# A change to a kernel

A Trainium2 kernel in Tile. Each change is traced through the code before it is run; then its result is given, and at the end why.

## The inputs

From the reference program:

~~~python
kernel_name = 'mk_perceiver_d4_seqx_r4_ac1f24'
~~~

The reference program's inputs, by name, type and shape:

~~~text
x: float32 [16, 64, 256]
ctx_768: float32 [16, 1024, 192]
mask_BxS2_bk0: bool [16, 1024]
L0_xattn_Wq: float32 [256, 256]
L0_xattn_Wk: float32 [256, 192]
L0_xattn_Wv: float32 [256, 192]
L0_xattn_Wo: float32 [256, 256]
L0_attn_ln_w: float32 [256]
L0_attn_ln_b: float32 [256]
L0_attn_in_proj_w: float32 [1288, 256]
L0_attn_conv_w: float32 [768, 4]
L0_attn_conv_b: float32 [768]
L0_attn_dt_bias: float32 [8]
L0_attn_A_log: float32 [8]
L0_attn_D: float32 [8]
L0_attn_norm_w: float32 [512]
L0_attn_out_proj_w: float32 [256, 512]
L0_ffn_gate_w: float32 [8, 256]
L0_ffn_up_w: float32 [8, 256, 256]
L0_ffn_up_b: float32 [8, 256]
L0_ffn_down_w: float32 [8, 256, 256]
L0_ffn_down_b: float32 [8, 256]
L0_ffn_sh_up_w: float32 [256, 256]
L0_ffn_sh_up_b: float32 [256]
L0_ffn_sh_down_w: float32 [256, 256]
L0_ffn_sh_down_b: float32 [256]
L1_xattn_Wq: float32 [256, 512]
L1_xattn_Wk: float32 [192, 512]
L1_xattn_Wv: float32 [192, 512]
L1_xattn_Wo: float32 [512, 256]
L1_xattn_bo: float32 [256]
L1_attn_norm_w: float32 [256]
L1_attn_in_proj_w: float32 [1024, 256]
L1_attn_in_proj_b: float32 [1024]
L1_attn_conv_w: float32 [512, 512, 4]
L1_attn_conv_b: float32 [512]
L1_attn_out_proj_w: float32 [256, 512]
L1_attn_out_proj_b: float32 [256]
L1_attn_A_log: float32 [512, 16]
L1_attn_D_param: float32 [512]
L1_attn_dt: float32 [512]
L1_attn_B_param: float32 [512, 16]
L1_attn_C_param: float32 [512, 16]
L1_ffn_gate_w: float32 [8, 256]
L1_ffn_w1: float32 [8, 256, 1024]
L1_ffn_b1: float32 [8, 1024]
L1_ffn_w2: float32 [8, 1024, 256]
L1_ffn_b2: float32 [8, 256]
L2_xattn_Wq: float32 [256, 512]
L2_xattn_Wk: float32 [192, 512]
L2_xattn_Wv: float32 [192, 512]
L2_xattn_Wo: float32 [512, 256]
L2_xattn_bo: float32 [256]
L2_attn_in_proj_w: float32 [1024, 256]
L2_attn_conv_w: float32 [512, 1, 4]
L2_attn_conv_b: float32 [512]
L2_attn_x_proj_w: float32 [48, 512]
L2_attn_dt_proj_w: float32 [512, 16]
L2_attn_dt_proj_b: float32 [512]
L2_attn_A_log: float32 [512, 16]
L2_attn_D: float32 [512]
L2_attn_norm_w: float32 [512]
L2_attn_out_proj_w: float32 [256, 512]
L2_ffn_gate_w: float32 [8, 256]
L2_ffn_correction_bias: float32 [8]
L2_ffn_Wg: float32 [8, 256, 128]
L2_ffn_Wu: float32 [8, 256, 128]
L2_ffn_Wd: float32 [8, 128, 256]
L2_ffn_Wg_s: float32 [256, 128]
L2_ffn_Wu_s: float32 [256, 128]
L2_ffn_Wd_s: float32 [128, 256]
L3_xattn_ln_x_g: float32 [192]
L3_xattn_ln_x_b: float32 [192]
L3_xattn_ln_l_g: float32 [256]
L3_xattn_ln_l_b: float32 [256]
L3_xattn_qn_g: float32 [64]
L3_xattn_kn_g: float32 [64]
L3_xattn_Wq: float32 [256, 256]
L3_xattn_Wkv: float32 [512, 192]
L3_xattn_Wlkv: float32 [512, 256]
L3_xattn_Wo: float32 [256, 256]
L3_xattn_bo: float32 [256]
L3_attn_Wq: float32 [256, 256]
L3_attn_Wk: float32 [256, 256]
L3_attn_Wv: float32 [256, 256]
L3_attn_Wo: float32 [256, 256]
L3_ffn_wg: float32 [256, 8]
L3_ffn_w1: float32 [8, 256, 1024]
L3_ffn_b1: float32 [8, 1024]
L3_ffn_w2: float32 [8, 1024, 256]
L3_ffn_b2: float32 [8, 256]
~~~

## The kernel

This version passes the check below. Parts that the changes do not touch are left out, as marked.

~~~python
from contextlib import ExitStack
import concourse.bass as bass
import concourse.tile as tile
from concourse import bass_utils, mybir
from concourse._compat import with_exitstack
from concourse.masks import make_identity
F32 = mybir.dt.float32
U8 = mybir.dt.uint8
AF = mybir.ActivationFunctionType
ALU = mybir.AluOpType
AX = mybir.AxisListType
PSUM = bass.MemoryType.PSUM
P = 128
B, TQ, D = 16, 64, 256
N = B * TQ
NT = N // P
S, C = 1024, 192
C1 = C - P
NKC = S // P
class Table:
    def __init__(self, *entries):
        self.at, self.n = {}, 0
# ... lines 23 to 41 left out
def bc(ap, axis, n):
    ap = ap.unsqueeze(axis)
    shape = list(ap.shape)
    shape[axis] = n
    return ap.to_broadcast(shape)
class Queue:
    def __init__(self, then, engine):
        self.then, self.engine = then, engine
# ... lines 50 to 55 left out
class Net:
    def __init__(self, ctx, tc, a):
# ... lines 58 to 61 left out
        self.resid = ctx.enter_context(tc.tile_pool(name="resid", bufs=1))
        self.wpool = ctx.enter_context(tc.tile_pool(name="w", bufs=5))
        self.small = ctx.enter_context(tc.tile_pool(name="small", bufs=2))
# ... lines 65 to 85 left out
        self.rctx = self.resid.tile([P, B, NKC], F32, name="rctx")
# ... lines 87 to 123 left out
    def col(self, name, i=0, n=1, p=P):
        lo, hi = COLS.at[name]
        return self.pcol[:p, lo + i : lo + i + n]
# ... lines 127 to 131 left out
        row = pool.tile([P, D], F32, name="row")
# ... lines 133 to 144 left out
    def in_order(self, ins, engine="pe"):
# ... lines 146 to 154 left out
    def mm(self, out, lhsT, rhs, start=True, stop=True):
        self.in_order(self.nc.tensor.matmul(out, lhsT=lhsT, rhs=rhs, start=start, stop=stop))
    def tr(self, out, in_):
        self.in_order(self.nc.tensor.transpose(out, in_, self.ident))
    def copy(self, i, out, in_):
        if i % 2 == 0:
            self.nc.vector.tensor_copy(out, in_)
        else:
            self.nc.scalar.copy(out, in_)
# ... lines 164 to 169 left out
    def layernorm(self, dst, src, eps=1e-5, twice=None, then=None):
        nc = self.nc
        st = self.small.tile([P, NT, 6], F32, tag="st", name="st")
# ... lines 173 to 218 left out
        st = self.small.tile([P, NKC, 6], F32, tag="st", name="st")
# ... lines 220 to 224 left out
    def xattn_direct(self, L):
        nc, tc, a = self.nc, self.tc, self.a
        dve, act = self.queue("dve", nc.vector), self.queue("act", nc.scalar)
        H = 16
# ... lines 229 to 231 left out
        wo = self.w(a[f"{L}_Wo"].rearrange("(k p) n -> p k n", p=P), [P, 4, D], "wo")
        with ExitStack() as es:
            one = es.enter_context(tc.tile_pool(name=f"{L}one", bufs=1))
            two = es.enter_context(tc.tile_pool(name=f"{L}two", bufs=2))
            thr = es.enter_context(tc.tile_pool(name=f"{L}thr", bufs=2))
            ps_s = es.enter_context(tc.tile_pool(name=f"{L}ps_s", bufs=2, space=PSUM))
            ps_t = es.enter_context(tc.tile_pool(name=f"{L}ps_t", bufs=3, space=PSUM))
            ps_o = es.enter_context(tc.tile_pool(name=f"{L}ps_o", bufs=1, space=PSUM))
            own = one.tile([P, 2], F32, name="own")
# ... lines 241 to 281 left out
            ctxs, kTs, os_ = {}, {}, {}
            both = ps_o.tile([P, 2, 4, TQ], F32, name="o")
            def project(b, piece):
# ... lines 285 to 287 left out
                c0, c1 = ctxs[b]
# ... lines 289 to 302 left out
                else:
                    jh = piece - 2
# ... lines 305 to 309 left out
                    for i in range(2):
                        for n in range(2):
                            rows, jj = slice(n * 64, (n + 1) * 64), 2 * jh + i
# ... lines 313 to 330 left out
            def least(ps):
                nm = self.small.tile([P, 1], F32, tag="nm", name="nm", bufs=4)
                dve.tensor_reduce(nm, ps, AX.X, ALU.max, negate=True)
                return nm
            def exps(ps, nm):
                pr = thr.tile([P, S], F32, tag="pr", name="pr", bufs=4)
# ... lines 337 to 342 left out
            def transposes(dst, pr, jh, copy):
                pt = ps_t.tile([P, 512], F32, tag="t", name="pst")
                for j in range(4):
                    jj = jh * 4 + j
                    self.tr(pt[:, j * P : (j + 1) * P], pr[:, jj * P : (jj + 1) * P])
                copy(dst[:, jh * 4 : jh * 4 + 4, :], pt.rearrange("p (j q) -> p j q", q=P))
            def values(b, c, pT):
                o = both[:, b % 2]
                for j in range(NKC):
                    for h in range(4):
                        self.mm(
                            o[32 * h : 32 * h + 32, c, :],
                            vs[b % 2][:, j, 4 * c + h, :],
                            pT[:, j, h // 2, (h % 2) * TQ : (h % 2 + 1) * TQ],
                            j == 0,
                            j == NKC - 1,
                        )
            def keep(b):
                if b % 2 == 0:
                    os_[b // 2] = two.tile([P, 4, 2, TQ], F32, tag="oT", name="oT")
# ... lines 363 to 380 left out
            prs = [exps(pss[e], least(pss[e])) for e in range(2)]
# ... lines 382 to 386 left out
            for i, (b, c) in enumerate(steps):
# ... lines 388 to 392 left out
                pT = thr.tile([P, NKC, 2, P], F32, tag="pT", name="pT")
# ... lines 394 to 416 left out
                prs, last = nxt, (b, c, pT)
# ... lines 418 to 421 left out
    def xattn_folded(self, L):
        nc, tc, a = self.nc, self.tc, self.a
        dve, act = self.queue("dve", nc.vector), self.queue("act", nc.scalar)
        H, DK = 8, 64
# ... lines 426 to 428 left out
        wo = self.w(a[f"{L}_Wo"].rearrange("(k p) n -> p k n", p=P), [P, 4, D], "wo")
        G, G2 = 4, 2
        T, T2 = G * TQ, G2 * TQ
        with ExitStack() as es:
            one = es.enter_context(tc.tile_pool(name=f"{L}one", bufs=1))
            two = es.enter_context(tc.tile_pool(name=f"{L}two", bufs=2))
            thr = es.enter_context(tc.tile_pool(name=f"{L}thr", bufs=3))
            ps_s = es.enter_context(tc.tile_pool(name=f"{L}ps_s", bufs=5, space=PSUM))
            ps_t = es.enter_context(tc.tile_pool(name=f"{L}ps_t", bufs=1, space=PSUM))
            ps_o = es.enter_context(tc.tile_pool(name=f"{L}ps_o", bufs=1, space=PSUM))
            same = one.tile([P, 32], F32, name="same")
# ... lines 440 to 445 left out
            qws, qTs, ctxs, cxs, pTs, outs, ocs, oTs = ({} for _ in range(8))
# ... lines 447 to 490 left out
            def load(b):
# ... lines 492 to 500 left out
                cxs[b] = two.tile([P, NKC, C], F32, tag="cx", name="cx")
                nc.sync.dma_start(out=cxs[b], in_=a["ctxP"][b])
                pTs[b] = two.tile([P, NKC, 16, 32], F32, tag="pT", name="pT")
            def scores(b, h, between):
                if h == 0:
                    load(b)
                c0, c1 = ctxs[b]
# ... lines 508 to 528 left out
            def least(pss):
                nm = self.small.tile([P, 8], F32, tag="nm", name="nm", bufs=4)
# ... lines 531 to 543 left out
            def exps(pss, m):
                prs = [thr.tile([P, 4, 256], F32, tag="pr", name="pr", bufs=4) for _ in range(2)]
                sm = self.small.tile([P, 8], F32, tag="sm", name="sm", bufs=4)
                for i in range(8):
                    act.activation(
# ... lines 549 to 551 left out
                        bias=m[:, i : i + 1],
# ... lines 553 to 571 left out
            def values(b, js, cols=slice(0, 512)):
                if js[0] == 0 and cols.start == 0:
                    outs[b] = [ps_o.tile([P, 512], F32, tag="o0", name="o0"), None]
                for j in js:
                    pT = pTs[b][:, j].rearrange("p q x -> p (q x)")
                    self.mm(outs[b][0][:, cols], cxs[b][:, j, 0:P], pT[:, cols], j == 0, j == NKC - 1)
            def others(b, cols=slice(0, 512)):
                if cols.start == 0:
                    outs[b][1] = ps_o.tile([P, 512], F32, tag="o1", name="o1")
                for j in range(NKC):
                    rows = slice((j % 2) * 64, (j % 2 + 1) * 64)
                    pT = pTs[b][:, j].rearrange("p q x -> p (q x)")
                    self.mm(outs[b][1][rows, cols], cxs[b][:, j, P:C], pT[:, cols], j < 2, j >= NKC - 2)
            def keep(b):
                if b % G2 == 0:
                    ocs[b // G2] = one.tile([P, 2, H, T2], F32, tag="oc", name="oc")
# ... lines 588 to 590 left out
            def heads(g2):
                oc = ocs[g2]
                oT = oTs[0] = one.tile([P, 4, T2], F32, tag="oT", name="oT")
                ps = ps_t.tile([P, 4, T2], F32, tag="t", name="pso")
                for m in range(4):
                    for i in range(2):
                        for hh in range(2):
                            h = 2 * m + hh
                            self.mm(
                                ps[hh * DK : (hh + 1) * DK, m, :], wv[:, i, h * DK : (h + 1) * DK], oc[:, i, h, :], i == 0, i == 1
                            )
                act.copy(oT, ps)
# ... lines 603 to 623 left out
            for i, (b, h) in enumerate(steps):
                ahead = steps[i + 1] if i + 1 < len(steps) else None
                g, at = (i + 1) // 8, (i + 1) % 8
                prs, sm = now
# ... lines 628 to 679 left out
    def mamba2(self):
        nc, tc, a = self.nc, self.tc, self.a
        dve, act = self.queue("dve", nc.vector), self.queue("act", nc.scalar)
        L = "L0_attn"
        HD, NH, T = 64, 8, TQ
        w_in = a[f"{L}_in_proj_wT"].rearrange("(k p) n -> p k n", p=P)
        wdt = self.w(w_in[:, :, 1280:1288], [P, 2, 8], "wdt")
        wx = self.w(w_in[:, :, 512:1280], [P, 2, 768], "wx")
        wz = self.w(w_in[:, :, 0:512], [P, 2, 512], "wz")
        wo = self.w(a[f"{L}_out_proj_wT"].rearrange("(k p) n -> p k n", p=P), [P, 4, D], "wo")
        halves = [slice(0, 64), slice(64, 128)]
        with ExitStack() as es:
# ... lines 692 to 783 left out
            bias = bc(self.bcast(f"{L}_dt_bias"), 1, NT)
# ... lines 785 to 835 left out
            tile_ps = es.enter_context(tc.tile_pool(name=f"{L}ps", bufs=1, space=PSUM))
# ... lines 837 to 876 left out
            def output(t, yT):
                po = tile_ps.tile([P, 512], F32, tag="o", name="po", bufs=2)
# ... lines 879 to 897 left out
        L = "L1_attn"
# ... lines 899 to 934 left out
    def mamba_conv(self):
        nc, tc, a = self.nc, self.tc, self.a
        dve, act = self.queue("dve", nc.vector), self.queue("act", nc.scalar)
        L = "L1_attn"
        w_in = self.w(a[f"{L}_in_proj_wT"].rearrange("(k p) n -> p k n", p=P), [P, 2, 1024], "w_in")
        wc = [self.w(a[f"{L}_conv_wT"][c * P : (c + 1) * P], [P, 4, 512], f"wc{c}") for c in range(4)]
        wo = self.w(a[f"{L}_out_proj_wT"].rearrange("(k p) n -> p k n", p=P), [P, 4, D], "wo")
# ... lines 942 to 948 left out
            row = one.tile([P, D], F32, name="row")
# ... lines 950 to 1086 left out
    def out_proj(self, oT, wo, pool):
        nc = self.nc
        K = oT.shape[1]
        for t in range(NT):
            ps = pool.tile([P, 512], F32, tag="m", name="po")
            for c in range(K):
                self.mm(ps[:, :D], oT[:, c, t * P : (t + 1) * P], wo[:, c, :], c == 0, c == K - 1)
            nc.vector.tensor_tensor(self.X[:, t, :], self.X[:, t, :], ps[:, :D], ALU.add)
    def mamba1(self):
        nc, tc, a = self.nc, self.tc, self.a
        dve, act = self.queue("dve", nc.vector), self.queue("act", nc.scalar)
        L = "L2_attn"
# ... lines 1099 to 1101 left out
        wx = self.w(a[f"{L}_x_proj_wT"].rearrange("(k p) n -> p k n", p=P), [P, 4, 48], "wx")
        wdt = self.w(a[f"{L}_dt_proj_wT"], [NS, 512], "wdt")
        wo = self.w(a[f"{L}_out_proj_wT"].rearrange("(k p) n -> p k n", p=P), [P, 4, D], "wo")
        with ExitStack() as es:
            one = es.enter_context(tc.tile_pool(name=f"{L}one", bufs=1))
            dram = es.enter_context(tc.tile_pool(name=f"{L}dram", bufs=1, space=bass.MemoryType.DRAM))
            d_C = dram.tile([NS, N], F32, name="d_C")
            u = one.tile([P, 4, N], F32, name="u")
# ... lines 1110 to 1113 left out
            dl2 = one.tile([P, N], F32, name="dl2")
# ... lines 1115 to 1124 left out
            def project(c):
                ps = pss[c] = big.tile([P, N], F32, tag="b", name="psi")
# ... lines 1127 to 1135 left out
            def tap(c):
                accs[c] = two.tile([P, B, TQ], F32, tag="cacc", name="cacc")
                act.mul(accs[c].rearrange("p b t -> p (b t)"), pss[c], self.col(f"{L}_conv_w", 4 * c + 3))
            def taps(c):
                src = pss[c].rearrange("p (b t) -> p b t", t=TQ)
                for k in (2, 1, 0):
                    d = 3 - k
                    dve.scalar_tensor_tensor(
                        accs[c][:, :, d:],
                        src[:, :, : TQ - d],
                        self.col(f"{L}_conv_w", 4 * c + k),
# ... lines 1147 to 1150 left out
            def silu(c):
                act.activation(
                    u[:, c, :], accs[c].rearrange("p b t -> p (b t)"), AF.Silu, bias=self.col(f"{L}_conv_b", c)
# ... lines 1154 to 1159 left out
            xr = pone.tile([48, N], F32, name="xr")
            def low(c):
                for n in range(2):
                    cols = slice(n * 512, (n + 1) * 512)
                    self.mm(px[:48, cols], wx[:, c, :], u[:, c, cols], c == 0, c == 3)
# ... lines 1165 to 1173 left out
            for c in range(4):
                for ins in (
                    nc.gpsimd.tensor_scalar(wo[:, c, :], wo[:, c, :], self.col(f"{L}_norm_w", c), None, ALU.mult),
                    nc.gpsimd.tensor_scalar(dD[:, c, :], self.ident, self.col(f"{L}_D", c), None, ALU.mult),
# ... lines 1178 to 1191 left out
            px = big.tile([P, N], F32, tag="b", name="px")
# ... lines 1193 to 1203 left out
            dls = [xn[:, :N], xn[:, N:], dl2, self.xnT[:, 0, :]]
            es_, ws = (pone.tile([P, 4, N], F32, name=n) for n in ("es", "ws"))
            def step(c):
                ps = pss[c] = big.tile([P, N], F32, tag="b", name="psd")
                for n in range(2):
                    cols = slice(n * 512, (n + 1) * 512)
                    self.mm(ps[:, cols], wdt[:, c * P : (c + 1) * P], xr[:NS, cols])
            def exp(c):
                bias = self.col(f"{L}_dt_proj_b", c)
                act.activation(es_[:, c], pss[c], AF.Abs, bias=bias)
                act.activation(es_[:, c], es_[:, c], AF.Exp, scale=-1.0)
            def rest(c):
                bias = self.col(f"{L}_dt_proj_b", c)
                dve.tensor_scalar(dls[c], pss[c], bias, 0.0, ALU.add, ALU.max)
                dve.tensor_scalar(ws[:, c], es_[:, c], 1.0, None, ALU.add)
                dve.scalar_tensor_tensor(es_[:, c], ws[:, c], 1.0, es_[:, c], ALU.subtract, ALU.subtract)
                dve.tensor_tensor(dls[c], dls[c], es_[:, c], ALU.subtract)
# ... lines 1221 to 1256 left out
            for c in range(4):
                dve.tensor_tensor(dls[c], dls[c], ws[:, c], ALU.add)
                du = two.tile([P, N], F32, tag="du", name="du")
# ... lines 1260 to 1272 left out
            ps_b = es.enter_context(tc.tile_pool(name=f"{L}ps_b", bufs=4, space=PSUM))
            thr = es.enter_context(tc.tile_pool(name=f"{L}thr", bufs=3))
            self.set_order(True)
            dBs, dgs, cbs, hs, rss, sqs = {}, {}, {}, {}, {}, {}
            py = ps_y.tile([P, 4, 512], F32, name="py")
# ... lines 1278 to 1289 left out
            def scan(i, n):
                hf, g, c = units[i]
                ch = slice(c * P, (c + 1) * P)
                pb = ps_b.tile([P, TK], F32, tag="b", name="pb")
                for t in range(4):
                    at = pb[:, t * P : (t + 1) * P]
                    if n == 0:
                        self.tr(at, dBs[hf, g, t][:, ch])
                    else:
                        self.mm(at, duT[:, 4 * hf + t, ch], dgs[hf, g][:, t, :])
# ... lines 1300 to 1305 left out
            def add(i, n):
                hf, g, c = units[i]
                ch = slice(c * P, (c + 1) * P)
                last = g == NG - 1 and n == G - 1
                if g == 0 and n == 0:
                    for t in range(4):
                        tok = slice((4 * hf + t) * P, (4 * hf + t + 1) * P)
                        self.in_order(
                            nc.tensor.matmul(
                                py[:, t, ch],
# ... lines 1316 to 1322 left out
                for t in range(4):
                    self.in_order(
                        nc.tensor.matmul(
                            py[:, t, ch],
# ... lines 1327 to 1334 left out
                if last:
                    y = zs[:, 4 * hf : 4 * hf + 4, ch]
                    dve.tensor_tensor(y, py[:, :, ch], y, ALU.mult)
# ... lines 1338 to 1353 left out
            def output(hf, t):
                tt = 4 * hf + t
                po = ps_b.tile([P, 512], F32, tag="b", name="po")
                for c in range(4):
                    self.mm(po[:, :D], u[:, c, tt * P : (tt + 1) * P], wo[:, c, :], c == 0, c == 3)
                X = self.X[:, tt, :]
                dve.scalar_tensor_tensor(X, po[:, :D], rss[hf][:, t : t + 1], X, ALU.mult, ALU.add)
# ... lines 1361 to 1385 left out
    def rms(self, x, pool, heads, bufs=1):
        nc = self.nc
        sq = pool.tile([P, heads, 64], F32, tag="sq", name="sq", bufs=bufs)
        rn = self.small.tile([P, heads], F32, tag="rn", name="rn")
        p, j, h, _ = x.shape
# ... lines 1391 to 1393 left out
        nc.gpsimd.tensor_tensor(rn, rn, self.mhalf[:, :heads], ALU.pow)
        nc.vector.tensor_tensor(x, x, bc(rn.rearrange("p (j h) -> p j h", j=j), 3, 64), ALU.mult)
    def context_weights(self):
        nc, L = self.nc, "L3_xattn"
        self.x3 = ExitStack()
        own = self.x3.enter_context(self.tc.tile_pool(name=f"{L}ctx", bufs=1))
# ... lines 1400 to 1406 stand in the diff
            pb = pool.tile([P, 512], F32, tag="m", name="pbx")
            for k, n in enumerate((P, C1)):
                bk = own.tile([P, P], F32, name=f"bk{k}")
# ... lines 1410 to 1415 stand in the diff
            for k, n in enumerate((P, C1)):
                self.mm(pm, mean[:n], wx[:n, k, :], k == 0, k == 1)
            for k in range(2):
                nc.vector.tensor_tensor(wx[:, k, :], wx[:, k, :], pm, ALU.subtract)
        return finish
    def xattn3(self):
        nc, tc, a = self.nc, self.tc, self.a
        dve, act = self.queue("dve", nc.vector), self.queue("act", nc.scalar)
        L = "L3_xattn"
        H, KT = 4, NKC + 1
        KEYS = KT * P
        wq = self.w(a[f"{L}_WqT"].rearrange("(k p) n -> p k n", p=P), [P, 2, D], "wq")
        wl = self.w(a[f"{L}_WlkvT"].rearrange("(k p) n -> p k n", p=P), [P, 2, 512], "wl")
        wo = self.w(a[f"{L}_WoT"].rearrange("(k p) n -> p k n", p=P), [P, 2, D], "wo")
        with ExitStack() as es:
            one = es.enter_context(tc.tile_pool(name=f"{L}one", bufs=1))
            two = es.enter_context(tc.tile_pool(name=f"{L}two", bufs=2))
# ... lines 1433 to 1439 stand in the diff
            off = two.tile([B, S], F32, tag="pr", name="off")
            nc.vector.tensor_copy(off, mask8)
            nc.vector.tensor_scalar(off, off, 1.0, -1e30, ALU.subtract, ALU.mult)
            for n in range(2):
# ... lines 1444 to 1447 left out
            pad = one.tile([B // 2, 2, 64], F32, name="pad")
            for i, v in enumerate((0.0, 1e30)):
                nc.gpsimd.memset(pad[:, i, :], v)
            halves = d_off.rearrange("(b two) k -> two b k", two=2)
            for i in range(2):
                for hh in range(2):
                    nc.sync.dma_start(out=halves[i, :, S + hh * 64 : S + hh * 64 + 64], in_=pad[:, (i + hh) % 2, :])
            gain = one.tile([P, 1], F32, name="gain")
            nc.vector.tensor_scalar(
                gain, self.col(f"{L}_qn_g"), self.col(f"{L}_kn_g"), -(64**-0.5), ALU.mult, ALU.mult
            )
            row = one.tile([P, D], F32, name="row")
# ... lines 1460 to 1473 stand in the diff
                return x, n, sq
            def roots(x, n, sq):
                rn = self.small.tile([P, 2 * H], F32, tag="rnk", name="rnk", bufs=6)
                r = rn[:, : n * H]
                dve.tensor_reduce(r, sq[:, : n * H], AX.X, ALU.add)
                nc.gpsimd.tensor_scalar(r, r, 1.0 / 64, 1e-16, ALU.mult, ALU.max)
                nc.gpsimd.tensor_tensor(r, r, self.mhalf[:, : n * H], ALU.pow)
                return x, r.rearrange("p (j h) -> p j h", j=n)
            def scale(x, r):
                dve.tensor_tensor(x, x, bc(r, 3, 64), ALU.mult)
# ... lines 1484 to 1489 stand in the diff
                    nc.sync.dma_start(out=offs[b], in_=d_off[b : b + 1, :].to_broadcast([P, KEYS]))
            def latents(b):
                own = slice(b % 2 * 64, b % 2 * 64 + 64)
                if b % 2 == 0:
                    pl = mid.tile([P, 512], F32, tag="m", name="pkl")
                    for k in range(2):
# ... lines 1496 to 1527 stand in the diff
            def pair(b, k, c):
                return kks[b % 2][:, k, 2 * c : 2 * c + 2, :].rearrange("p h d -> p (h d)")
            def keys_T(b, j, copy):
                if j == 0:
# ... lines 1532 to 1534 left out
                    for n in range(2):
                        turn(pt, 2 * c + n, pair(b, 2 * j + n, c))
                copy(st["kT"][:, :, 2 * j * P : 2 * j * P + 2 * P], pt.rearrange("p (c k) -> p c k", c=2))
            def latents_T(b):
                pt = mid.tile([P, 512], F32, tag="m", name="ptl")
# ... lines 1540 to 1550 stand in the diff
                    for r in range(2):
                        u, rows = (r ^ c) * 64, slice(r * 64, r * 64 + 64)
                        self.mm(pss[c][u : u + 64, : hi - lo], qb[rows, c, b, :], st["kT"][rows, c, lo:hi])
                return pss
            def least(b, pss, lo, hi, prs, nms, c):
                nm = self.small.tile([P, 1], F32, tag="nm3", name="nm3", bufs=12)
                dve.tensor_tensor_reduce(
# ... lines 1558 to 1584 stand in the diff
            rs = one.tile([P, NT], F32, name="rs")
            def norm(g):
                for t in range(4 * g, 4 * g + 4):
                    dve.bn_stats(stats[:, t, :], self.X[:, t, :])
                    dve.bn_aggr(mv[:, t, :], stats[:, t, :])
                ts = slice(4 * g, 4 * g + 4)
                self.rsqrt(rs[:, ts], mv[:, ts, 1], 1.0 + 1e-5, 1e-10, 4)
            def normed(g):
                for t in range(4 * g, 4 * g + 4):
                    dve.tensor_scalar(
                        self.xn[:, t, :], self.X[:, t, :], mv[:, t, 0:1], rs[:, t : t + 1], ALU.subtract, ALU.mult
                    )
            def norm_T(g):
                for c in range(2):
# ... lines 1599 to 1601 left out
                    dve.tensor_scalar(
                        self.xnT[:, c, g * 512 : (g + 1) * 512],
                        ps,
                        self.col(f"{L}_ln_l_g", c),
                        self.col(f"{L}_ln_l_b", c),
# ... lines 1607 to 1609 left out
            def queries(i):
# ... lines 1611 to 1617 left out
                q = two.tile([P, 2, H, 64], F32, tag="q", name="q")
                act.copy(q, ps.rearrange("p (t h d) -> p t h d", t=2, h=H))
# ... lines 1620 to 1653 left out
            keys_T(0, 2, act.copy)
            latents_T(0)
            late = roots(*late)
            scale(*late)
            norm(1)
# ... lines 1659 to 1669 stand in the diff
                keys_T(b, 3, act.copy)
                if more:
                    lat = latents(b + 1)
                    p0 = square(*project(b + 1, 0))
                    lat = square(*lat)
                psl = scores(b, S, KEYS)
                pss = scores(b, 512, S)
                for c in range(2):
                    least(b, psl, S, KEYS, prs, nms, c)
                    least(b, pss, 512, S, prs, nms, c)
# ... lines 1680 to 1685 stand in the diff
                    p1 = project(b + 1, 1)
                dve.reciprocal(sums[:, 1:2], sums[:, 1:2])
                if more:
                    p1 = square(*p1)
                act.mul(prs[1], prs[1], sums[:, 1:2])
# ... lines 1691 to 1699 left out
                    scale(*lat)
                    if b == 0:
                        norm_T(1)
                if 1 <= b <= 3:
                    q = roots(*q)
# ... lines 1705 to 1728 stand in the diff
                    queries_T(b, q[0])
                if b % 2 == 0 and b > 0:
# ... lines 1731 to 1739 stand in the diff
    def attn3(self):
        nc, tc, a = self.nc, self.tc, self.a
        dve, act = self.queue("dve", nc.vector), self.queue("act", nc.scalar)
        L = "L3_attn"
        H, HD = 16, 16
        wqk = self.wpool.tile([P, 2, 2, D], F32, tag="w", name="wqk")
        for i, n in enumerate(("Wq", "Wk")):
            nc.gpsimd.dma_start(out=wqk[:, :, i, :], in_=a[f"{L}_{n}"].rearrange("(k p) n -> p k n", p=P))
        wv = self.w(a[f"{L}_Wv"].rearrange("(k p) n -> p k n", p=P), [P, 2, D], "wv")
        wo = self.w(a[f"{L}_Wo"].rearrange("(k p) n -> p k n", p=P), [P, 2, D], "wo")
        with ExitStack() as es:
# ... lines 1751 to 1754 left out
            own = one.tile([P, 4], F32, name="own")
            nc.gpsimd.memset(own, 0.0)
            for h in range(4):
                nc.gpsimd.memset(own[32 * h : 32 * h + 32, h : h + 1], 1.0 / HD)
            augs, vs = [], []
            for i in range(2):
                aug = one.tile([P, 2 * H, 32], F32, name=f"aug{i}")
                nc.gpsimd.memset(aug, 0.0)
                augs.append(aug)
            for i in range(4):
                v = one.tile([P, H, HD + 1], F32, name=f"v{i}")
                nc.gpsimd.memset(v, 1.0)
                vs.append(v)
            w4 = wqk.rearrange("p k i (h d) -> p (k i h) d", d=HD)
            wm = one.tile([P, 4 * H], F32, name="wm")
            nc.vector.tensor_reduce(wm, w4, AX.X, ALU.add)
            nc.vector.tensor_scalar(wm, wm, 1.0 / HD, None, ALU.mult)
            nc.vector.tensor_tensor(w4, w4, bc(wm, 2, HD), ALU.subtract)
            self.norm_T(mid, "m")
            self.set_order(True)
            st = [{} for _ in range(NT)]
            def project(t):
                tok = slice(t * P, (t + 1) * P)
# ... lines 1778 to 1780 left out
                pv = mid.tile([P, 512], F32, tag="m", name="pv")
                for k in range(2):
                    self.mm(pv[:, :D], self.xnT[:, k, tok], wv[:, k, :], k == 0, k == 1)
                st[t]["p"] = ps, pv
            def keep(t):
                ps, pv = st[t].pop("p")
                ps3 = ps.rearrange("p (h d) -> p h d", d=HD)
                aug = augs[t % 2]
                sq = two.tile([P, 2 * H, HD], F32, tag="sq", name="sq")
                act.activation(sq, ps3, AF.Square, scale=float((HD - 1) ** -0.5))
                act.copy(aug[:, :, :HD], ps3)
                act.copy(vs[t % 4][:, :, :HD], pv[:, :D].rearrange("p (h d) -> p h d", d=HD))
                dve.tensor_reduce(aug[:, :, HD], sq, AX.X, ALU.add)
            def channels(t):
                pts = []
                for i in range(2):
                    pt = mid.tile([P, 4, P], F32, tag="m", name="pt")
                    for c in range(4):
                        h = i * H + 4 * c
                        self.tr(pt[:, c, :], augs[t % 2][:, h : h + 4, :].rearrange("p h d -> p (h d)"))
                    pts.append(pt)
# ... lines 1802 to 1805 left out
            def queries(t):
                qb = st[t]["qb"] = two.tile([P, 4, 2, 4, TQ], F32, tag="qb", name="qb")
                src = st[t].pop("t")[0].rearrange("p c (b q) -> p c b q", q=TQ)
                for h in range(2):
                    act.mul(qb[:, :, :, h, :], src, own[:, h : h + 1])
                for h in range(2, 4):
                    dve.tensor_scalar(qb[:, :, :, h, :], src, own[:, h : h + 1], None, ALU.mult)
            def scores(t):
                qb, ka = st[t].pop("qb"), st[t].pop("ka")
                ps = ps_s.tile([P, 8, 2, TQ], F32, tag="s", name="pss")
                for g in range(8):
                    c, h = divmod(2 * g, 4)
                    for b in range(2):
                        for hh in range(2):
                            r = slice(64 * hh, 64 * hh + 64)
                            self.mm(ps[r, g, b, :], qb[:, c, b, h + hh, :], ka[:, c, b * TQ : (b + 1) * TQ])
                pr = st[t]["pr"] = two.tile([P, 8, 2, TQ], F32, tag="pr", name="pr")
                mx = two.tile([P, 8, 2], F32, tag="mx", name="mx")
                dve.tensor_reduce(mx, ps, AX.X, ALU.max)
                dve.tensor_tensor(pr, ps, bc(mx, 3, TQ), ALU.subtract)
            def exps(t):
                act.activation(st[t]["pr"], st[t]["pr"], AF.Exp)
            def probs_T(t):
                pr = st[t].pop("pr")
                pT = st[t]["pT"] = two.tile([P, 8, 2, TQ], F32, tag="pT", name="pT")
                for i, copy in enumerate((act.copy, dve.tensor_copy)):
                    pt = mid.tile([P, 4, 2, TQ], F32, tag="m", name="ptp")
                    for g in range(4):
                        self.tr(
                            pt[:, g].rearrange("p h q -> p (h q)"), pr[:, 4 * i + g].rearrange("p b k -> p (b k)")
                        )
                    copy(pT[:, 4 * i : 4 * i + 4], pt)
            def values(t):
                pT, v = st[t].pop("pT"), vs[t % 4]
                o = mid.tile([P, 512], F32, tag="m", name="o")
                o3 = o[:, : H * (HD + 1)].rearrange("p (h d) -> p h d", h=H)
                for h in range(H):
                    for b in range(2):
                        r = slice(b * 64, (b + 1) * 64)
                        self.mm(o3[r, h, :], pT[r, h // 2, h % 2, :], v[r, h, :])
                ri = two.tile([P, H], F32, tag="ri", name="ri")
                dve.reciprocal(ri, o3[:, :, HD])
                on = st[t]["on"] = two.tile([P, H, HD], F32, tag="on", name="on")
                dve.tensor_tensor(on, o3[:, :, :HD], bc(ri, 2, HD), ALU.mult)
            def values_T(t):
# ... lines 1851 to 1854 left out
                st[t]["po"] = pt
            def keep_T(t):
                oT = st[t]["oT"] = two.tile([P, 2, P], F32, tag="oT", name="oT")
                dve.tensor_copy(oT, st[t].pop("po")[:, : 2 * P].rearrange("p (c q) -> p c q", c=2))
            def output(t):
                oT = st[t].pop("oT")
                py = mid.tile([P, 512], F32, tag="m", name="py")
                for c in range(2):
                    self.mm(py[:, :D], oT[:, c, :], wo[:, c, :], c == 0, c == 1)
# ... lines 1864 to 1871 left out
            for i in range(NT + 1):
# ... lines 1873 to 1875 left out
                if last:
                    values(i - 1)
# ... lines 1878 to 1890 left out
                if now:
                    probs_T(i)
# ... lines 1893 to 1897 left out
    def gate_logits(self, wg, pool, tag, dst):
        ps = pool.tile([P, 512], F32, tag=tag, name="pgate")
# ... lines 1900 to 1902 left out
        self.nc.vector.tensor_copy(dst, ps[:, : NT * 8].rearrange("p (t e) -> p t e", e=8))
    def softmax8(self, s):
# ... lines 1905 to 1907 left out
        nc.vector.tensor_tensor(s, s, bc(m, 2, 8), ALU.subtract)
# ... lines 1909 to 1918 left out
    def ranks(self, dst, s, n, pool):
# ... lines 1920 to 1922 left out
        other, own = bc(s, 2, n), bc(s, 3, n)
        nc.vector.tensor_tensor(gt, other, own, ALU.is_gt)
        nc.vector.tensor_tensor(eq, other, own, ALU.is_equal)
        nc.vector.tensor_tensor(eq, eq, bc(self.lt8[:, :n, :n], 1, NT), ALU.mult)
        nc.vector.tensor_tensor(gt, gt, eq, ALU.add)
        nc.vector.tensor_reduce(dst, gt, AX.X, ALU.add)
    def add_down_bias(self, comb, i, big, mid, pool, more=None):
        nc = self.nc
        pc = big.tile([P, N], F32, tag="b", name="pc")
        for t in range(NT):
            nc.tensor.transpose(pc[:8, t * P : (t + 1) * P], comb[:, t, :], self.ident)
        cT = pool.tile([9, N], F32, name="combT")
        nc.gpsimd.memset(cT, 1.0)
        nc.vector.tensor_copy(cT[:8], pc[:8, :])
        for t in range(NT):
            tok = slice(t * P, (t + 1) * P)
# ... lines 1939 to 1943 left out
    def experts(self, comb, hidden, act, w_up, w_down, b_up, big, mid, two):
        nc = self.nc
        HC = hidden // P
        for e in range(8):
            wu, wd = w_up(e), w_down(e)
            hT = two.tile([P, HC, N], F32, tag="hT", name="hT")
            for c in range(HC):
                ps = big.tile([P, N], F32, tag="b", name="pu")
# ... lines 1952 to 1960 left out
                nc.scalar.activation(hT[:, c, :], ps, act, bias=self.col(b_up, e * HC + c))
# ... lines 1962 to 1968 left out
    def moe_pools(self, es, L):
        tc = self.tc
        return (
            es.enter_context(tc.tile_pool(name=f"{L}one", bufs=1)),
            es.enter_context(tc.tile_pool(name=f"{L}two", bufs=2)),
            es.enter_context(tc.tile_pool(name=f"{L}big", bufs=2, space=PSUM)),
            es.enter_context(tc.tile_pool(name=f"{L}mid", bufs=4, space=PSUM)),
        )
    def choose(self, wg, d_x, one, mid):
# ... lines 1978 to 1982 left out
        oh, upto, prev, on = (one.tile([P, 8, J], F32, name=n) for n in ("oh", "upto", "prev", "on"))
# ... lines 1984 to 2007 left out
        dve.tensor_tensor(d, pg3, bc(best[:, 0], 2, 8), ALU.subtract)
# ... lines 2009 to 2020 left out
        dve.tensor_tensor(prev, upto, oh, ALU.subtract)
# ... lines 2022 to 2053 left out
        at = one.tile([P, J, NG + 1], F32, name="at")
# ... lines 2055 to 2102 left out
        weight, row, none = (one.tile([P, NG], F32, name=f"row{k}") for k in range(3))
# ... lines 2104 to 2119 left out
    def expert(self, xg, n, wu, wd, bias, act, weight, to, g, d_y, sent, big, mid, two, full=1):
        nc = self.nc
        W, HC = n * P, 8
        pt = mid.tile([P, 2, W], F32, tag="m", name="pxg")
# ... lines 2124 to 2129 left out
        per = N // W
        for c0 in range(0, HC, per):
# ... lines 2132 to 2137 left out
        po = mid.tile([P, 512], F32, tag="m", name="pd")
# ... lines 2139 to 2159 left out
        row = one.tile([P, N], F32, name="numbers")
        self.nc.gpsimd.iota(row, [[1, N]], base=0, channel_multiplier=0, allow_small_or_imprecise_dtypes=True)
# ... lines 2162 to 2166 left out
    def add_sent(self, d_y, sent, last, src, g, row, one, pool, mid):
        nc = self.nc
        sync = mybir.DependencyInfo(mybir.DependencyClass.Sync, mybir.DependencyReason.DATA)
        own = one.tile([P, 1], F32, name="own")
# ... lines 2171 to 2193 left out
        L = "L0_ffn"
# ... lines 2195 to 2237 left out
        L = "L1_ffn"
# ... lines 2239 to 2262 left out
            of = one.tile([P, NG], F32, name="of")
# ... lines 2264 to 2303 left out
        L = "L2_ffn"
        NG, I = 4, P
# ... lines 2306 to 2351 left out
    def ffn3(self):
        nc, a = self.nc, self.a
        L = "L3_ffn"
        CAP = 2 * N // 8
        wg = self.w(a[f"{L}_wg"].rearrange("(k p) n -> p k n", p=P), [P, 2, 8], "wg")
        with ExitStack() as es:
# ... lines 2358 to 2367 left out
            p, oh, pq, _, prod, gate = self.choose(wg, d_x, one, mid)
# ... lines 2369 to 2382 left out
            for e in range(8):
# ... lines 2384 to 2387 left out
                bias = self.col(f"{L}_b1", e * 8, 8)
# ... lines 2389 to 2416 left out
    L = "L0_xattn"
# ... lines 2418 to 2421 left out
    for L in ("L1_xattn", "L2_xattn"):
# ... lines 2423 to 2426 left out
    L = "L0_attn"
    d[f"{L}_in_proj_wT"] = i[f"{L}_in_proj_w"].T
    d[f"{L}_out_proj_wT"] = i[f"{L}_out_proj_w"].T
    L = "L1_attn"
# ... lines 2431 to 2433 left out
    L = "L2_attn"
# ... lines 2435 to 2514 left out
~~~

## The check

Each version is built for the chip and then run in the instruction-level simulator with its race detector on. The run must end, and the outputs must be finite and agree with the reference within bounds. A version can fail by a data race, a semaphore race, a deadlock, NaN or inf, wrong values, a read of memory that it has not written, or a refusal by the build. The simulator fills memory that was never written with NaN and refuses most reads of bytes that still belong to an earlier tile. Tile gives a tile its slot at its first write; tiles of one tag take their slots in the order in which the code first writes them, while other ready work may be reordered; a deadlock over slots is found when the kernel is built. The race detector takes semaphore waits and drains, with what follows from them, as order. Queue order serves between TensorE's matmuls and transposes, except in the row-tile case below; on another engine it does not order a compute instruction's write after an earlier compute instruction's read, whatever the distance. It also counts as data races, when nothing orders them, two engines on one PSUM bank and 32-partition quadrant, reads included; two matmuls from different row tiles of one tiling mode into one bank and quadrant; and two Pool instructions in which different Q7 cores both read or both write the same 16 partitions, the cores being counted from each operand's start partition. A wait on an engine's compute instruction covers its earlier compute instructions. Most reads of SBUF or PSUM bytes last written under another tensor's name are refused, padding included.

## Change 1, to the kernel above

~~~diff
--- before.py
+++ after.py
@@ -1400,7 +1400,8 @@
         wx = own.tile([P, 2, 512], F32, name="wx")
         nc.gpsimd.dma_start(out=wx, in_=self.a[f"{L}_WkvT"].rearrange("(k p) n -> p k n", p=P))
         bx = own.tile([P, 512], F32, name="bx")
-        self.wx, self.bx = wx, bx
+        vb = own.tile([P, 2], F32, name="vb")
+        self.wx, self.bx, self.vb = wx, bx, vb
         mean = own.tile([P, P], F32, name="mean")
         nc.gpsimd.memset(mean, 1.0 / C)
         def finish(pool):
@@ -1410,6 +1411,12 @@
                 nc.vector.tensor_scalar(bk, self.ones, self.col(f"{L}_ln_x_b", k), None, ALU.mult)
                 self.mm(pb, bk[:n], wx[:n, k, :], k == 0, k == 1)
             nc.scalar.copy(bx, pb)
+            pv = pool.tile([P, 512], F32, tag="m", name="pvb")
+            for c in range(2):
+                for k, n in enumerate((P, C1)):
+                    ch = slice(D + c * P, D + (c + 1) * P)
+                    self.mm(pv[:, c : c + 1], wx[:n, k, ch], self.col(f"{L}_ln_x_b", k, p=n), k == 0, k == 1)
+            nc.scalar.copy(vb, pv[:, :2])
             for k in range(2):
                 nc.vector.tensor_scalar(wx[:, k, :], wx[:, k, :], self.col(f"{L}_ln_x_g", k), None, ALU.mult)
             pm = pool.tile([P, 512], F32, tag="m", name="pmx")
@@ -1433,7 +1440,7 @@
             dram = es.enter_context(tc.tile_pool(name=f"{L}dram", bufs=1, space=bass.MemoryType.DRAM))
             mid = es.enter_context(tc.tile_pool(name=f"{L}mid", bufs=7, space=PSUM))
             ps_o = es.enter_context(tc.tile_pool(name=f"{L}ps_o", bufs=1, space=PSUM))
-            wx, bx = self.wx, self.bx
+            wx, bx, vb = self.wx, self.bx, self.vb
             d_off = dram.tile([B, KEYS], F32, name="d_off")
             mask8 = two.tile([B, S], U8, tag="pr", name="mask8")
             nc.scalar.dma_start(out=mask8, in_=a["mask"])
@@ -1460,14 +1467,12 @@
             lo, hi = ROWS.at[f"{L}_bo"]
             nc.scalar.dma_start(out=row, in_=a["prow"][:, lo:hi].to_broadcast([P, D]))
             qb = one.tile([P, 2, B, TQ], F32, name="qb")
-            oT = one.tile([P, 2, N], F32, name="oT")
-            kks, vvs = [], []
+            kks = []
             for i in range(2):
-                for lst, nm in ((kks, "kk"), (vvs, "vv")):
-                    x = one.tile([P, KT, H, 64], F32, name=f"{nm}{i}")
-                    nc.gpsimd.memset(x[64 - 64 * i : 128 - 64 * i, NKC], 0.0)
-                    lst.append(x)
-            ctxs, offs, kvl, st = {}, {}, {}, {}
+                x = one.tile([P, KT, H, 64], F32, name=f"kk{i}")
+                nc.gpsimd.memset(x[64 - 64 * i : 128 - 64 * i, NKC], 0.0)
+                kks.append(x)
+            ctxs, cxs, offs, kvl, vls, pTs, pls, ocs, oTs, st = ({} for _ in range(10))
             def square(x, n):
                 sq = two.tile([P, 2 * H, 64], F32, tag="sq", name="sq")
                 act.activation(sq[:, : n * H].rearrange("p (j h) d -> p j h d", j=n), x, AF.Square)
@@ -1484,6 +1489,9 @@
             def load(b):
                 if b < B:
                     ctxs[b] = self.load_ctxT(two, b)
+            def load_cx(b):
+                cxs[b] = two.tile([P, NKC, C], F32, tag="cx", name="cx")
+                nc.sync.dma_start(out=cxs[b], in_=a["ctxP"][b])
             def load_off(b):
                 if b < B:
                     offs[b] = two.tile([P, KEYS], F32, tag="offb", name="offb")
@@ -1496,32 +1504,30 @@
                         self.mm(pl, self.xnT[:, k, b * TQ : b * TQ + P], wl[:, k, :], k == 0, k == 1)
                     kvl[0] = two.tile([P, 512], F32, tag="kvl", name="kvl")
                     act.copy(kvl[0], pl)
-                for i, dst in enumerate((kks[b % 2], vvs[b % 2])):
-                    nc.gpsimd.tensor_copy(
-                        dst[own, NKC].rearrange("p h d -> p (h d)"), kvl[0][own, i * D : (i + 1) * D]
-                    )
+                    vl = vls[b // 2] = two.tile([P, H, 64], F32, tag="vl", name="vl")
+                    nc.gpsimd.tensor_tensor(vl.rearrange("p h d -> p (h d)"), kvl[0][:, D:], bx[:, D:], ALU.subtract)
+                nc.gpsimd.tensor_copy(kks[b % 2][own, NKC].rearrange("p h d -> p (h d)"), kvl[0][own, :D])
                 return kks[b % 2][:, NKC : NKC + 1], 1
             def project(b, j):
                 c0, c1 = ctxs[b]
-                kk, vv = kks[b % 2], vvs[b % 2]
-                pp = [mid.tile([P, 512], F32, tag="m", name="pkv") for _ in range(2)]
+                kk = kks[b % 2]
+                pp = [mid.tile([P, 512], F32, tag="m", name="pk") for _ in range(2)]
                 for n in range(2):
                     jj = 4 * n + j
-                    self.mm(pp[n], c0[:, jj * P : (jj + 1) * P], wx[:, 0, :], True, False)
+                    self.mm(pp[n][:, :D], c0[:, jj * P : (jj + 1) * P], wx[:, 0, :D], True, False)
                 for n in range(2):
                     r = slice(n * 64, (n + 1) * 64)
-                    self.mm(pp[n], c1[r, j * P : (j + 1) * P], wx[r, 1, :], False, True)
+                    self.mm(pp[n][:, :D], c1[r, j * P : (j + 1) * P], wx[r, 1, :D], False, True)
                 for n in range(2):
-                    for i, dst in enumerate((kk, vv)):
-                        jj = 4 * n + j
-                        dve.scalar_tensor_tensor(
-                            dst[:, 2 * j + n].rearrange("p h d -> p (h d)"),
-                            pp[n][:, i * D : (i + 1) * D],
-                            self.rctx[:, b, jj : jj + 1],
-                            bx[:, i * D : (i + 1) * D],
-                            ALU.mult,
-                            ALU.add,
-                        )
+                    jj = 4 * n + j
+                    dve.scalar_tensor_tensor(
+                        kk[:, 2 * j + n].rearrange("p h d -> p (h d)"),
+                        pp[n][:, :D],
+                        self.rctx[:, b, jj : jj + 1],
+                        bx[:, :D],
+                        ALU.mult,
+                        ALU.add,
+                    )
                 return kk[:, 2 * j : 2 * j + 2], 2
             def turn(pt, at, x):
                 self.tr(pt[:, at * P : (at + 1) * P], x)
@@ -1540,11 +1546,12 @@
                 for c in range(2):
                     turn(pt, c, pair(b, NKC, c))
                 act.copy(st["kT"][:, :, S:], pt[:, : 2 * P].rearrange("p (c k) -> p c k", c=2))
-            def last_T(prs):
+            def last_T(b, prs):
+                pls[b] = two.tile([P, 2, P], F32, tag="pl", name="pl", bufs=3)
                 pt = mid.tile([P, 512], F32, tag="m", name="pto")
                 for c in range(2):
                     turn(pt, c, prs[c][:, S:])
-                act.copy(st["pT"][:, :, NKC, :], pt[:, : 2 * P].rearrange("p (c q) -> p c q", c=2))
+                act.copy(pls[b], pt[:, : 2 * P].rearrange("p (c q) -> p c q", c=2))
             def scores(b, lo, hi):
                 pss = [mid.tile([P, 512], F32, tag="m", name="pss") for _ in range(2)]
                 for c in range(2):
@@ -1558,27 +1565,66 @@
                     prs[c][:, lo:hi], pss[c][:, : hi - lo], offs[b][:, lo:hi], 1.0, nms[c], ALU.add, ALU.min, nm
                 )
                 nms[c] = nm
-            def probs_T(c, pr):
+            def probs_T(b, c, pr):
+                if c == 0:
+                    pTs[b] = two.tile([P, NKC, 2, P], F32, tag="pT", name="pT")
+                r = self.rctx[:, b, :].rearrange("p (n j) -> p j n", n=2)
                 for jh in range(2):
                     pt = mid.tile([P, 512], F32, tag="m", name="ptp")
                     for j in range(4):
                         turn(pt, j, pr[:, (4 * jh + j) * P : (4 * jh + j + 1) * P])
-                    act.copy(st["pT"][:, c, 4 * jh : 4 * jh + 4, :], pt.rearrange("p (j q) -> p j q", q=P))
-            def values(b, c):
-                for j in range(KT):
-                    for h in range(2):
-                        u = (h ^ c) * TQ
-                        self.mm(
-                            st["po"][h * 64 : (h + 1) * 64, c * TQ : (c + 1) * TQ],
-                            vvs[b % 2][:, j, 2 * c + h, :],
-                            st["pT"][:, c, j, u : u + TQ],
-                            j == 0,
-                            j == KT - 1,
-                        )
+                    dve.tensor_tensor(
+                        pTs[b][:, 4 * jh : 4 * jh + 4, c, :].rearrange("p (j n) q -> p j n q", n=2),
+                        pt.rearrange("p (j n q) -> p j n q", j=2, n=2),
+                        bc(r[:, 2 * jh : 2 * jh + 2], 3, P),
+                        ALU.mult,
+                    )
+            def tile_of(b, k):
+                return cxs[b][:, 4 * (k % 2) + k // 2], pTs[b][:, k].rearrange("p c q -> p (c q)")
+            def values(b):
+                st["o"] = ps_o.tile([P, 2, 2 * P], F32, tag="o", name="o")
+                for k in range(NKC):
+                    cx, pT = tile_of(b, k)
+                    self.mm(st["o"][:, 0, :], cx[:, :P], pT, k == 0, False)
+            def others(b):
+                for k in range(NKC):
+                    cx, pT = tile_of(b, k)
+                    self.mm(st["o"][k % 2 * 64 : k % 2 * 64 + 64, 1, :], cx[:, P:], pT, False, k >= NKC - 2)
+                if b % 2 == 0:
+                    ocs[0] = one.tile([P, 2, 2 * H // 2, 2, TQ], F32, tag="oc", name="oc")
+                act.copy(ocs[0][:, :, :, b % 2, :], st["o"].rearrange("p i (h q) -> p i h q", q=TQ))
+            def heads(m):
+                po = mid.tile([P, 512], F32, tag="m", name="poh")
+                po = po[:, : 2 * P].rearrange("p (c q) -> p c q", c=2)
+                for c in range(2):
+                    for i in range(2):
+                        for hh in range(2):
+                            h = 2 * c + hh
+                            self.mm(
+                                po[hh * 64 : hh * 64 + 64, c, :],
+                                wx[:, i, D + h * 64 : D + (h + 1) * 64],
+                                ocs[0][:, i, 2 * c + (hh ^ c)].rearrange("p b q -> p (b q)"),
+                                c == 0 and i == 0,
+                                False,
+                            )
+                for c in range(2):
+                    for bb in range(2):
+                        for hh in range(2):
+                            u = (hh ^ c) * TQ
+                            self.mm(
+                                po[hh * 64 : hh * 64 + 64, c, bb * TQ : (bb + 1) * TQ],
+                                vls[m][:, 2 * c + hh, :],
+                                pls[2 * m + bb][:, c, u : u + TQ],
+                                False,
+                                c == 1 and bb == 1,
+                            )
+                oT = oTs[m] = two.tile([P, 2, P], F32, tag="oT", name="oT")
+                for c in range(2):
+                    act.activation(oT[:, c], po[:, c], AF.Identity, bias=vb[:, c : c + 1])
             def output(t):
                 ps = mid.tile([P, 512], F32, tag="m", name="po")
                 for c in range(2):
-                    self.mm(ps[:, :D], oT[:, c, t * P : (t + 1) * P], wo[:, c, :], c == 0, c == 1)
+                    self.mm(ps[:, :D], oTs[t][:, c, :], wo[:, c, :], c == 0, c == 1)
                 dve.tensor_tensor(self.X[:, t, :], self.X[:, t, :], ps[:, :D], ALU.add)
             stats = one.tile([P, NT, 6], F32, name="stats")
             mv = one.tile([P, NT, 2], F32, name="mv")
@@ -1659,11 +1705,11 @@
             for b in range(B):
                 more = b + 1 < B
                 load(b + 2)
+                load_cx(b)
                 load_off(b + 1)
                 prs = [two.tile([P, KEYS], F32, tag="pr", name="pr") for _ in range(2)]
                 nms = [3e38, 3e38]
                 sums = self.small.tile([P, 2], F32, tag="sums", name="sums")
-                st["po"] = ps_o.tile([P, 2 * TQ], F32, tag="o", name="po")
                 pss = scores(b, 0, 512)
                 for c in range(2):
                     least(b, pss, 0, 512, prs, nms, c)
@@ -1680,6 +1726,8 @@
                     act.activation(prs[c], prs[c], AF.Exp, bias=nms[c], scale=-1.0, accum_out=sums[:, c : c + 1])
                 if more:
                     p0, lat = roots(*p0), roots(*lat)
+                if b > 0:
+                    values(b - 1)
                 dve.reciprocal(sums[:, 0:1], sums[:, 0:1])
                 act.mul(prs[0], prs[0], sums[:, 0:1])
                 if more:
@@ -1705,24 +1753,25 @@
                 if more:
                     p2 = roots(*p2)
                     late = project(b + 1, 3)
-                st["pT"] = one.tile([P, 2, KT, P], F32, tag="pT", name="pT")
-                probs_T(0, prs[0])
+                if b > 0:
+                    others(b - 1)
+                probs_T(b, 0, prs[0])
                 if more:
                     keys_T(b + 1, 0, act.copy)
-                last_T(prs)
+                last_T(b, prs)
                 if more:
                     late = square(*late)
-                probs_T(1, prs[1])
+                probs_T(b, 1, prs[1])
                 if more:
                     scale(*p1)
                     late = roots(*late)
                     scale(*p2)
                     latents_T(b + 1)
                     keys_T(b + 1, 1, act.copy)
+                if b % 2 == 0 and b > 0:
+                    heads(b // 2 - 1)
                 if 1 <= b <= 3:
                     scale(*q)
-                values(b, 0)
-                values(b, 1)
                 if more:
                     keys_T(b + 1, 2, act.copy)
                 if 1 <= b <= 3:
@@ -1731,9 +1780,11 @@
                     output(b // 2 - 1)
                 if more:
                     scale(*late)
-                act.copy(oT[:, :, b * TQ : (b + 1) * TQ], st["po"].rearrange("p (c q) -> p c q", c=2))
                 if 1 <= b <= NT:
                     nc.gpsimd.tensor_tensor(self.X[:, b - 1, :], self.X[:, b - 1, :], row, ALU.add)
+            values(B - 1)
+            others(B - 1)
+            heads(NT - 1)
             output(NT - 1)
             self.set_order(False)
         self.x3.close()
~~~

### Trace

**Step 1. Hunks in order.**
- H1, H2: new `vb` [P,2]; PSUM `pv` (tag m), four N=1 matmuls; ScalarE copy to `vb`.
- H3: binds `vb`.
- H4: drops `oT`, `vvs`.
- H5: `load_cx`, tag cx [P,8,192], from `ctxP`.
- H6: `vl` (tag vl) on GpSimd; `project` keeps only K, `pp[n][:, :D]`.
- H7: `last_T` writes `pls[b]` (tag pl, bufs 3).
- H8: `probs_T` on DVE with `rctx` into tag pT (pool two); new `values`, `others` (PSUM `o` [P,2,256]), `ocs`, `heads`, `oTs`.
- H9 to H12: call order; `values(b-1)`, `others(b-1)`, `heads` delayed; tail calls.

**Step 2. `vb`.** Groups c=0 and c=1 share a bank but run one after the other: c=0 ends at k=1 before the start of c=1 clears the bits, and the data of column 0 stays. k=0 uses 128 rows and k=1 uses rows 0:64, both from row 0, so the row tiles coincide at their start. The matmuls are traced before `tensor_scalar(wx...ln_x_g)`, so they read the unscaled `wx`, and Tile puts the WAR wait on the scaling. The result is V's bias per channel, as partition columns. Operands are SBUF float32, the output PSUM.

**Step 3. Algebra.** V of a context key is rctx·(ctx·wx) + bx. The probabilities sum to one over context and latent keys, so out = Σctx p·rctx·ctx·wx + Σlat p·(v − bx) + bx. This matches `vl = kvl[:, D:] - bx[:, D:]` and `bias=vb[:, c]`. `vl` holds both batches of the pair (rows 0:64 and 64:128). The other batch's rows meet zero probabilities, because `pad` puts 1e30 there and the exp runs with scale −1. Both GpSimd inputs are fully written SBUF tiles that start at partition 0.

**Step 4. Key order.** `project` stores slot k = 2j+n from ctx tile jj = 4n+j. `tile_of` picks 4·(k%2)+k//2: k=0→0, k=1→4, k=2→1, k=7→7, which agrees. `r[p,j,n] = rctx[4n+j]`. For jh=1 the slots 4..7 are (j 2..3, n 0..1) and `r[:, 2:4]` is used. The DVE op has one PSUM input and three free dims. Whether `ctxP` orders the tokens of a tile as `load_ctxT` does is left out.

**Step 5. Accumulation in `o`.** The tile is 2·256·4 = 2048 B, exactly one bank. `values` k=0 has start=True with M=128, so it clears the bits of the whole bank on all four quadrants. k=1..7 accumulate into columns 0:256. Can `others`, with start=False throughout, add onto the previous batch's data? The Trainium skill, "PSUM — Partial Sum Buffer", states that a matmul without `first_mm` overwrites where the bit is clear, and names as valid the idiom of one `first_mm` per bank and quadrant with disjoint columns. k=0 overwrites rows 0:64 of columns 256:512, k=1 overwrites rows 64:128, and later k add. No other matmul touches this bank between `values(b-1)` and `others(b-1)`, since `ps_o` holds only this tag. Both write full 128-row contractions, so no row tiles differ. `values` never sets stop; the same skill page says `last_mm` has no observable effect. All 512 columns on 128 partitions are written before the `act.copy`.

**Step 6. The split of the 64 extra channels.** Rows 0:64 and 64:128 of `o[:,1]` hold partial sums over even and odd slots. `heads` contracts with `wx[:, 1, ...]` over 128 rows, which needs rows 64:128 to repeat rows 0:64. `project` already reads `wx[r, 1]` for r = 64:128 against ctx tile 4+j, which requires that same repetition, after scaling and mean subtraction over all partitions. The sum of both halves is therefore formed by the contraction.

**Step 7. `heads` flags and indices.** `po` covers columns 0:256. The matmul (c0,i0,hh0) starts on quadrants 0-1 and (c0,i0,hh1) on quadrants 2-3, which are independent zero regions. (c0,i1) adds. (c1,i0) has start=False on columns 128:256 whose bits were just cleared, so it overwrites; (c1,i1) and the latent matmuls add. The columns of `o` are (c, u, q), so slot 2c+u. `scores` places head r of pair c at u = r^c, so head hh sits at slot 2c+(hh^c), as read. `pls[...][:, c, u:u+TQ]` uses the same u. `2 * H // 2` = 4 slots. `po[:, c]` columns are (bb, q), the 128 tokens of tile m, which `output(m)` uses as lhsT.

**Step 8. Lifetimes, by hand.**
- `cx` (2 bufs): at b=2, `load_cx(2)` needs the slot of cx0, released by `others(0)` in trip 1. Free.
- `pT` (2): pT(b) is first written after `others(b-1)`; pT(b-2) is long released.
- `pl` (3): trip 2 writes pl2 while pl0 and pl1 wait for `heads(0)` later in trip 2: three live. Trip 3 holds pl2, pl3; trip 4 holds pl2..pl4. The tail has pl14, pl15.
- `vl` (2): vl0 comes before the loop, vl1 from `latents(2)` in trip 1, `heads(0)` frees vl0 in trip 2, vl2 comes in trip 3.
- `oc` (1): `others(0)` in trip 1 allocates, `others(1)` in trip 2 fills half 1, `heads(0)` follows in trip 2, `others(2)` allocates in trip 3. At the end `others(14)` runs in trip 15, then `others(15)`, `heads(7)`.
- `o` (1): `values(b-1)` follows the copy in `others(b-2)` of the previous trip.
- `output(b//2-1)` follows `heads(b//2-1)` in the same trip.

None exceeds its count.

**Step 9. `mid`, 7 banks.** `heads` takes one more tile after `keys_T(b+1,1)`, consumed at once by ScalarE. `project` tiles are evacuated inside `project`. The two activations on `po` are one engine, after the matmuls, under Tile's bank tracking. The removed `act.copy(oT...)` carried only the release of the old `po`, now carried by the copy in `others`. In `project`, row tiles r=0:64 and 64:128 still go to separate tiles `pp[0]`, `pp[1]`.

**Step 10. SBUF per partition.** Removed: `oT` 8192, `vvs` 2·9216 = 18432, old `pT` 9216; total 35840. Added: cx 2·6144 = 12288, vl 2048, pl 3072, pT 16384, oc 4096, oT 2048, vb about 32; total 39968. Growth is about 4 KiB. The full total cannot be formed, since pool lines are left out.

**Step 11. Removed names.** `vvs`, `oT`, `st["pT"]` and `st["po"]` have no remaining use in the printed lines; lines 1620-1653 and 1691-1699 are left out.

**Step 12. Weighing.** No printed line yields a certain fault. The riskiest new access is `others` writing `st["o"][..., 1, :]` with start=False; it is closed by `k == 0` in `values`, a 128-partition start in the same one-bank tile with no other start between. Residual risks are the 4 KiB growth, a check on groups without start or stop, and the unseen `ctxP` layout. The forecast is a pass.

Verdict before the run: it passes the check (chance of passing: 70 in 100).

### Result

The version passed the check. It also gave the right result on a Trainium2 chip.

## Why change 1 passed

A near version failed with a data race:

~~~text
PsumBankConflict: PSUM bank conflict (core 0): PE WRITE(poh_23078) and the earlier PE WRITE(poh_23078) both use PSUM bank 6, partitions 0-31, and nothing orders them: the earlier instruction is PE instruction #12959 and engine PE is only synchronized with PE instructions through #12944. PSUM collision: two Tensor Engine matmuls from different row tiles (stationary operands at SBUF partitions 0 and 64, tiling mode 64x64) write the same PSUM bank quadrant (partitions 0-63 and 0-63) without ordering. The PE array runs different row tiles of one tiling mode concurrently; on trn2 this is NRT error 1004 (PSUM_COLLISION) at 4 or more fp32 columns per matmul and silently wrong sums at 1-2 columns.
[cut]
~~~

From that version to this one:

~~~diff
--- before.py
+++ after.py
@@ -1610,13 +1610,12 @@
                 for c in range(2):
                     for bb in range(2):
-                        own = slice(bb * 64, bb * 64 + 64)
                         for hh in range(2):
                             u = (hh ^ c) * TQ
                             self.mm(
                                 po[hh * 64 : hh * 64 + 64, c, bb * TQ : (bb + 1) * TQ],
-                                vls[m][own, 2 * c + hh, :],
-                                pls[2 * m + bb][own, c, u : u + TQ],
+                                vls[m][:, 2 * c + hh, :],
+                                pls[2 * m + bb][:, c, u : u + TQ],
                                 False,
-                                True,
+                                c == 1 and bb == 1,
                             )
                 oT = oTs[m] = two.tile([P, 2, P], F32, tag="oT", name="oT")
~~~

The most fragile place is the latent part of `heads`, where four matmuls per `c` add into the one-bank tile `po`. In the near version the operands were sliced by `own`: bb=0 read rows 0:64 and bb=1 rows 64:128, while both wrote partitions `hh * 64 : hh * 64 + 64`. The message names that shape: stationary operands at partitions 0 and 64, tiling mode 64x64, bank 6, outputs on partitions 0-63. The pair is likely bb=0 and bb=1 at hh=0.

The deciding rule is in the message, and the Trainium skill, "PSUM — Partial Sum Buffer", agrees: different row tiles of one tiling mode may not write one bank and quadrant at once, even at disjoint columns, and queue order does not separate them.

`vls[m][:, 2 * c + hh, :]` and `pls[2 * m + bb][:, c, u : u + TQ]` contract over all 128 rows, so only one row tile exists and queue order suffices. The sum is unchanged because `pad` puts 1e30 on the other batch's latent keys, which gives them probability zero, and `vl` is written with finite values on all 128 partitions. The changed stop flag is likely not the cause of the race that the message names; that edit alone was not run. The version also gave right results on the chip.

The trace in hindsight. The forecast was right, but the trace never tested row tiles for the latent matmuls in `heads`, the risk the near version exposes. Step 7 checked only flags and indices there; step 3 supplied the zero probabilities that make the full-row form valid. Steps 5 and 7 closed the start=False accumulation correctly.

Step 9 is false in "carried only the release of the old `po`": that copy also wrote `oT` for `output`, a role now held by the activations into `oTs[m]`. The sums of step 10 recount to 35840 and 39968.

Steps 4, 6, 8 (vl0) and 11 rested on left-out lines. The pass settles the SBUF growth, the acceptance of the flags, the `ctxP` order and the repeated `wx` rows.

To carry over. When a change adds matmuls that write one PSUM bank and quadrant, check the start partition and row count of each stationary operand, not only the start flags: 64-row slices at partitions 0 and 64 are different row tiles, which queue order does not separate when they are of one tiling mode. A 128-row contraction avoids this where the extra rows are written, finite and meet zero weights.
